# Rescheduling of the weight quantisation, its scales and coefficients, and the LayerNorm and softmax steps across the Vector, Pool, Scalar, Tensor and Sync streams

A Trainium2 kernel in raw Bass, reviewed for correctness before it was run.

## The reference

~~~python
import numpy as np
import jax
import jax.numpy as jnp
def _softmax(x, axis=-1):
    return jax.nn.softmax(x, axis=axis)
def _gelu(x):
    return jax.nn.gelu(x, approximate=True)
def _silu(x):
    return jax.nn.silu(x)
def _sigmoid(x):
    return jax.nn.sigmoid(x)
def _layernorm(x, axis=-1, eps=1e-05):
    m = jnp.mean(x, axis=axis, keepdims=True)
    v = jnp.var(x, axis=axis, keepdims=True)
    return (x - m) / jnp.sqrt(v + eps)
def _scatter_add(tgt, idx, src, axis=0):
    return tgt.at[idx].add(src)
def _segment_sum(src, seg, n):
    return jax.ops.segment_sum(src, seg, n)
kernel_name = 'mk_flamingo_gated_d1_seqx_r4_825e32'
def setup_inputs(seed: int=0):
    np.random.seed(seed)
    _w = jnp.asarray
    def _rec_inputs():
        import jax
        import jax.numpy as jnp
        _rk = jax.random.key(seed)
        x = 7.22e-05 + 1 * jax.random.normal(jax.random.fold_in(_rk, 1), (4, 512, 512), jnp.float32)
        _lenS = 512 - jax.random.randint(jax.random.fold_in(_rk, 7), (4,), 0, max(1, 512 // 4) + 1, jnp.int32)
        _lenS2 = 512 - jax.random.randint(jax.random.fold_in(_rk, 8), (4,), 0, max(1, 512 // 4) + 1, jnp.int32)
        _ctx_1024P = jax.random.normal(jax.random.fold_in(_rk, 11), (4, 16, 256), jnp.float32)
        _ctx_1024c = jax.random.dirichlet(jax.random.fold_in(_rk, 511), 0.3 * jnp.ones((16,), jnp.float32), (4, 512))
        _ctx_1024t = jnp.einsum('bsk,bkd->bsd', _ctx_1024c, _ctx_1024P)
        _ctx_1024t = _ctx_1024t * jax.lax.rsqrt(jnp.mean(jnp.square(_ctx_1024t)) + 1e-12) * 0.953939
        ctx_1024 = 2.81802e-05 + 1.00001 * (_ctx_1024t + 0.3 * jax.random.normal(jax.random.fold_in(_rk, 611), (4, 512, 256), jnp.float32))
        _g = jax.random.normal(jax.random.fold_in(_rk, 9001), (2, 1), jnp.float32)
        _g = jnp.sign(_g) * jnp.maximum(jnp.abs(_g), 1.0) + (_g == 0) * 1.0
        g_xattn = _g[0]
        g_ffn = _g[1]
        return (x, ctx_1024, g_xattn, g_ffn)
    x, ctx_1024, g_xattn, g_ffn = _rec_inputs()
    def _L0_xattn_setup():
        import jax, jax.numpy as jnp
        import numpy as np
        key = jax.random.key(seed)
        ks = jax.random.split(key, 6)
        B, L, N, C, D = (8, 128, 512, 256, 128)
        return {'teacher_logits': jax.random.normal(ks[0], (B, L, N), dtype=jnp.float32), 'teacher_features': jax.random.normal(ks[1], (B, N, C), dtype=jnp.float32), 'Wq': jax.random.normal(ks[2], (D, C), dtype=jnp.float32) * (1.0 / np.sqrt(C)), 'bq': jnp.zeros((D,), dtype=jnp.float32), 'Wk': jax.random.normal(ks[3], (D, C), dtype=jnp.float32) * (1.0 / np.sqrt(C)), 'bk': jnp.zeros((D,), dtype=jnp.float32)}
    _L0_xattn_all = _L0_xattn_setup()
    _L0_xattn_in = {k: v for k, v in _L0_xattn_all.items() if k in ('Wq', 'bq', 'Wk', 'bk')}
    del _L0_xattn_all
    def _L0_ffn_setup():
        import jax, jax.numpy as jnp
        import numpy as np
        D_MODEL = 512
        D_EXPERT = 2048
        EPS = 1e-08
        def ternary_quant(w):
            scale = jnp.mean(jnp.abs(w)) + EPS
            q = jnp.clip(jnp.round(w / scale), -1.0, 1.0) * scale
            return w + jax.lax.stop_gradient(q - w)
        key = jax.random.key(seed)
        k_x, k_up, k_gate, k_down = jax.random.split(key, 4)
        std_in = 1.0 / np.sqrt(D_MODEL)
        std_exp = 1.0 / np.sqrt(D_EXPERT)
        return {'x': jax.random.normal(k_x, (4, 512, D_MODEL), dtype=jnp.float32), 'W_up': jax.random.normal(k_up, (D_EXPERT, D_MODEL), dtype=jnp.float32) * std_in, 'W_gate': jax.random.normal(k_gate, (D_EXPERT, D_MODEL), dtype=jnp.float32) * std_in, 'W_down': jax.random.normal(k_down, (D_MODEL, D_EXPERT), dtype=jnp.float32) * std_exp}
    _L0_ffn_all = _L0_ffn_setup()
    _L0_ffn_in = {k: v for k, v in _L0_ffn_all.items() if k in ('W_up', 'W_gate', 'W_down')}
    del _L0_ffn_all
    return {'x': x, 'ctx_1024': ctx_1024, 'g_xattn': g_xattn, 'g_ffn': g_ffn, 'L0_xattn_Wq': _L0_xattn_in['Wq'], 'L0_xattn_bq': _L0_xattn_in['bq'], 'L0_xattn_Wk': _L0_xattn_in['Wk'], 'L0_xattn_bk': _L0_xattn_in['bk'], 'L0_ffn_W_up': _L0_ffn_in['W_up'], 'L0_ffn_W_gate': _L0_ffn_in['W_gate'], 'L0_ffn_W_down': _L0_ffn_in['W_down']}
def reference(x, ctx_1024, g_xattn, g_ffn, L0_xattn_Wq, L0_xattn_bq, L0_xattn_Wk, L0_xattn_bk, L0_ffn_W_up, L0_ffn_W_gate, L0_ffn_W_down):
    import jax
    import jax.numpy as jnp
    def _L0_xattn_ref(teacher_logits, teacher_features, Wq, bq, Wk, bk):
        import jax, jax.numpy as jnp
        import numpy as np
        query = jnp.einsum('bnc,dc->bnd', teacher_features, Wq) + bq
        key = jnp.einsum('bnc,dc->bnd', teacher_features, Wk) + bk
        energy = jnp.einsum('bnd,bmd->bnm', query, key)
        attention = jax.nn.softmax(energy, axis=-1)
        x_m = jnp.einsum('bln,bmn->blm', teacher_logits, attention)
        return x_m
    def _L0_ffn_ref(x, W_up, W_gate, W_down):
        import jax, jax.numpy as jnp
        import numpy as np
        D_MODEL = 512
        D_EXPERT = 2048
        EPS = 1e-08
        def ternary_quant(w):
            scale = jnp.mean(jnp.abs(w)) + EPS
            q = jnp.clip(jnp.round(w / scale), -1.0, 1.0) * scale
            return w + jax.lax.stop_gradient(q - w)
        wu = ternary_quant(W_up)
        wg = ternary_quant(W_gate)
        wd = ternary_quant(W_down)
        up = jnp.einsum('bsd,ed->bse', x, wu)
        gate = jnp.einsum('bsd,ed->bse', x, wg)
        hidden = jax.nn.silu(up) * gate
        return jnp.einsum('bse,de->bsd', hidden, wd)
    x = x + jnp.tanh(g_xattn[0]) * _L0_xattn_ref(_layernorm(x, axis=-1), ctx_1024, L0_xattn_Wq, L0_xattn_bq, L0_xattn_Wk, L0_xattn_bk)
    x = x + jnp.tanh(g_ffn[0]) * _L0_ffn_ref(_layernorm(x, axis=-1), L0_ffn_W_up, L0_ffn_W_gate, L0_ffn_W_down)
    return x
_drawn_inputs = setup_inputs
def setup_inputs(seed=0):
    import zlib
    import numpy as np
    out = dict(_drawn_inputs(seed))
    spreads = {'L0_xattn_bq': (0.0, 0.1), 'L0_xattn_bk': (0.0, 0.1)}
    factors = {}
    for name, (base, spread) in spreads.items():
        noise = np.random.default_rng([zlib.crc32(name.encode()), seed]).standard_normal(out[name].shape)
        drawn = base * np.exp(spread * noise) if base else spread * noise
        out[name] = jnp.asarray(drawn.astype(out[name].dtype))
    for name, factor in factors.items():
        out[name] = (out[name] * factor).astype(out[name].dtype)
    return out
~~~

## The kernel before

This version passed the check below.

~~~python
from contextlib import ExitStack
import concourse.bass as bass
from concourse import mybir
def gated_block_kernel(nc, x, xT, ctxT, wqkT, bqk, gates, wugT, wdT, out):
    F32, F16, BF16 = mybir.dt.float32, mybir.dt.float16, mybir.dt.bfloat16
    ALU, ACT, AX = mybir.AluOpType, mybir.ActivationFunctionType, mybir.AxisListType
    from concourse.bass_isa import ReduceOp
    ds = bass.ds
    P = 128
    NB, ROWS, DM = x.shape
    NC = ctxT.shape[2]
    KD = DM // P
    NT = ROWS // P
    NE = wdT.shape[1]
    WCOLS = NE * KD * P
    NABS = 4
    ACOLS = WCOLS // NABS
    TCH = WCOLS // (2 * NT)
    LN_EPS, Q_EPS = 1e-5, 1e-8
    XS = 2.0 ** 10
    HS = 2.0 ** -3
    assert (NB, NT, KD, NE) == (4, 4, 4, 16) and DM * XS * XS < 65504.0 ** 2 and DM * DM * HS < 65504.0
    stack = ExitStack()
    with stack:
        def sb(name, shape, dt=F32):
            return stack.enter_context(nc.sbuf_tensor(name, shape, dt))
        def sem(name):
            return stack.enter_context(nc.semaphore(name))
        x_sb = sb("x_sb", [P, NB * NT * DM])
        xt_sb = sb("xt_sb", [P, NT, KD, P])
        xh = sb("xh", [P, NB * KD * ROWS], F16)
        xl = sb("xl", [P, NB * KD * ROWS], F16)
        w_st = sb("w_st", [P, 2 * WCOLS])
        t_ug = sb("t_ug", [P, 2 * WCOLS], BF16)
        NCTX, NQK, NAT = NC * ROWS, ROWS, KD * ROWS
        shared = sb("shared", [P, NCTX + 2 * NQK + 2 * NAT + 2 * DM])
        o = 0
        ctx_sb = shared[:, o:o + NCTX]; o += NCTX
        q_sb = shared[:, o:o + NQK]; o += NQK
        k_sb = shared[:, o:o + NQK]; o += NQK
        AT0 = o; o += 2 * NAT
        p_sb = [shared[:, o + j * DM:o + (j + 1) * DM] for j in range(2)]
        t_d = shared[:, 0:WCOLS // 2].bitcast(BF16)
        o = AT0 + NAT
        a_sb = [shared[:, o + j * ROWS:o + (j + 1) * ROWS] for j in range(2)]; o += 2 * ROWS
        h_sb = [shared[:, o + j * ROWS:o + (j + 1) * ROWS] for j in range(2)]; o += 2 * ROWS
        hh = [shared[:, o + j * ROWS // 2:o + (j + 1) * ROWS // 2].bitcast(F16) for j in range(2)]; o += ROWS
        hl = [shared[:, o + j * ROWS // 2:o + (j + 1) * ROWS // 2].bitcast(F16) for j in range(2)]; o += ROWS
        x2n = [sb(f"x2n{j}", [P, DM]) for j in range(2)]
        below = sb("below", [P, TCH], BF16)
        wqk = sb("wqk", [P, NC, 2, P])
        bqk_sb = sb("bqk_sb", [P, 2])
        gate_sb = sb("gate_sb", [P, 2])
        tanh_sb = sb("tanh_sb", [P, 2])
        ident = sb("ident", [P, P])
        mhalf = sb("mhalf", [P, 1])
        mone = sb("mone", [P, 1])
        nmax = sb("nmax", [P, NT])
        zsum = sb("zsum", [P, NT])
        rz = sb("rz", [P, NT])
        st1, mv1 = sb("st1", [P, NT, 6]), sb("mv1", [P, NT, 2])
        st2, mv2 = sb("st2", [P, NT, 6]), sb("mv2", [P, NT, 2])
        ve1, r1, tr1, km1 = (sb(n, [P, NT]) for n in ("ve1", "r1", "tr1", "km1"))
        ve2, r2 = sb("ve2", [P, NT]), sb("r2", [P, NT])
        wabs = sb("wabs", [P, 3, NABS])
        wred = sb("wred", [P, 3, 4])
        scale = sb("scale", [P, 3])
        thr = sb("thr", [P, 3])
        nthr = sb("nthr", [P, 3])
        su = sb("su", [P, 1])
        kap0, kap = sb("kap0", [P, 1]), sb("kap", [P, 1])
        c0, c1, c_out = sb("c0", [P, 1]), sb("c1", [P, 1]), sb("c_out", [P, 1])
        bank = [stack.enter_context(nc.psum_tensor(f"bank{j}", [P, 512], F32)) for j in range(8)]
        ps_q, ps_k = bank[0], bank[1]
        ps_e = bank[2:4]
        ps_x = bank[4:6]
        ps_pt, ps_x2t = bank[6], bank[7]
        ps_up, ps_gate = [bank[0], bank[2]], [bank[1], bank[3]]
        ps_o = bank[4:8]
        d_qk, d_gate, d_ctx, d_x, d_out = (sem(n) for n in ("d_qk", "d_gate", "d_ctx", "d_x", "d_out"))
        d_xt = [sem(f"d_xt{i}") for i in range(NT)]
        d_w = [[sem(f"d_w{m}{c}") for c in range(NABS)] for m in range(3)]
        s_id, s_const, s_tanh, s_abs, s_red, s_thr, s_coef = (
            sem(n) for n in ("s_id", "s_const", "s_tanh", "s_abs", "s_red", "s_thr", "s_coef"))
        s_proj, s_e, s_pt, s_xm, s_x2t = (sem(n) for n in ("s_proj", "s_e", "s_pt", "s_xm", "s_x2t"))
        s_qk, s_exp, s_at, s_y, s_xh = (sem(n) for n in ("s_qk", "s_exp", "s_at", "s_y", "s_xh"))
        s_max, s_rz, s_pn, s_bs, s_ln1, s_x1, s_ln2, s_x2n, s_xl = (
            sem(n) for n in ("s_max", "s_rz", "s_pn", "s_bs", "s_ln1", "s_x1", "s_ln2", "s_x2n", "s_xl"))
        s_below, s_tug, s_td = sem("s_below"), sem("s_tug"), sem("s_td")
        s_pool, s_r1, s_r2 = sem("s_pool"), sem("s_r1"), sem("s_r2")
        s_up, s_gt, s_dn, s_bank = (sem(n) for n in ("s_up", "s_gt", "s_dn", "s_bank"))
        s_a, s_hh, s_h, s_hl, s_out = (sem(n) for n in ("s_a", "s_hh", "s_h", "s_hl", "s_out"))
        def x_tile(b, i):
            return x_sb[:, ds(b * (NT * DM) + i * DM, DM)]
        def at_batch(b):
            return shared[:, ds((b % 2) * NAT + AT0, NAT)].rearrange("p (k m) -> p k m", k=KD)
        def ln_batch(t, b):
            return t[:, ds(b * (KD * ROWS), KD * ROWS)].rearrange("p (k t) -> p k t", k=KD)
        def hold(eng, s, value):
            eng.wait_ge(s, value)
            eng.nop(nofuse=True)
        block = stack.enter_context(nc.Block())
        @block.sync
        def _(sp):
            sp.dma_start(wqk[:, :, :, :], wqkT).then_inc(d_qk, 16)
            sp.dma_start(bqk_sb[:, :], bqk).then_inc(d_qk, 16)
            def load_ctx(b):
                sp.dma_start(ctx_sb, ctxT[ds(b, 1)].rearrange("b p c r -> p (b c r)")).then_inc(d_ctx, 16)
            def load_xt(b, i):
                sp.dma_start(xt_sb[:, i, :, :],
                             xT[ds(b, 1), i].rearrange("b p k t -> p (b k) t")).then_inc(d_xt[i], 16)
            load_ctx(0)
            sp.dma_start(gate_sb[:, :], gates).then_inc(d_gate, 16)
            for i in range(NT):
                load_xt(0, i)
            for c in range(NABS):
                sp.dma_start(w_st[:, c * ACOLS:(c + 1) * ACOLS],
                             wugT[0][:, c * ACOLS:(c + 1) * ACOLS]).then_inc(d_w[0][c], 16)
            sp.wait_ge(s_proj, 2)
            load_ctx(1)
            for c in range(NABS):
                sp.dma_start(w_st[:, WCOLS + c * ACOLS:WCOLS + (c + 1) * ACOLS],
                             wugT[1][:, c * ACOLS:(c + 1) * ACOLS]).then_inc(d_w[1][c], 16)
            with sp.Fori(0, NB - 2) as b:
                sp.wait_ge(s_proj, b * 2 + 4)
                load_ctx(b + 2)
                for i in range(NT):
                    sp.wait_ge(s_xm, b * NT + i + 1)
                    load_xt(b + 1, i)
            sp.wait_ge(s_tug, NT * 2)
            for c in range(NABS):
                sp.dma_start(w_st[:, c * ACOLS:(c + 1) * ACOLS],
                             wdT.rearrange("p e n -> p (e n)")[:, c * ACOLS:(c + 1) * ACOLS]).then_inc(d_w[2][c], 16)
            for i in range(NT):
                sp.wait_ge(s_xm, (NB - 2) * NT + i + 1)
                load_xt(NB - 1, i)
            with sp.Fori(0, NB) as b:
                for j in range(NT):
                    sp.wait_ge(s_out, b * NT + j + 1)
                    sp.dma_start(out[ds(b, 1), j * P:(j + 1) * P, :].rearrange("b p n -> p (b n)"),
                                 x_tile(b, j)).then_inc(d_out, 16)
            sp.wait_ge(d_out, 16 * NB * NT)
        @block.gpsimd
        def _(pool):
            def load_x(b):
                if b > 0:
                    pool.wait_ge(d_x, 16 * b)
                pool.dma_start(x_sb[:, b * NT * DM:(b + 1) * NT * DM].rearrange("p (i n) -> p i n", i=NT),
                               x[b].rearrange("(i p) n -> p i n", p=P)).then_inc(d_x, 16)
            load_x(0)
            pool.memset(ident[:, :], 0.0).then_inc(s_id, 1)
            pool.memset(mhalf[:, :], -0.5).then_inc(s_const, 1)
            pool.memset(mone[:, :], -1.0).then_inc(s_const, 1)
            pool.wait_ge(s_id, 1)
            pool.affine_select(out=ident[:, :], in_=ident[:, :], compare_op=ALU.not_equal, fill=1.0, base=0,
                               pattern=[[-1, P]], channel_multiplier=1).then_inc(s_id, 1)
            reds = [0]
            def red(ins):
                reds[0] += 1
                ins.then_inc(s_red, 1)
                pool.wait_ge(s_red, reds[0])
            def weight_scale(m):
                pool.wait_ge(s_abs, NABS * (m + 1))
                red(pool.tensor_tensor(wred[:, m, 0:2], wabs[:, m, 0:2], wabs[:, m, 2:4], ALU.add))
                red(pool.tensor_tensor(wred[:, m, 2:3], wred[:, m, 0:1], wred[:, m, 1:2], ALU.add))
                red(pool.partition_all_reduce(wred[:, m, 3:4], wred[:, m, 2:3], P, ReduceOp.add))
                red(pool.tensor_scalar(scale[:, m:m + 1], wred[:, m, 3:4], 1.0 / (P * WCOLS), Q_EPS, ALU.mult, ALU.add))
                red(pool.tensor_scalar(thr[:, m:m + 1], scale[:, m:m + 1], 0.5, 0.0, ALU.mult, ALU.add))
                pool.tensor_scalar(nthr[:, m:m + 1], scale[:, m:m + 1], -0.5, 0.0, ALU.mult, ALU.add).then_inc(s_thr, 1)
            CH = 5
            def rstd1(b, i):
                n = (b * NT + i) * CH
                hold(pool, s_ln1, b * NT + i + 1)
                pool.tensor_scalar(ve1[:, i:i + 1], mv1[:, i, 1:2], LN_EPS, 1.0, ALU.add, ALU.mult).then_inc(s_pool, 1)
                hold(pool, s_pool, n + 1)
                pool.tensor_tensor(r1[:, i:i + 1], ve1[:, i:i + 1], mhalf[:, :], ALU.pow).then_inc(s_pool, 1)
                hold(pool, s_pool, n + 2)
                pool.tensor_tensor(tr1[:, i:i + 1], r1[:, i:i + 1], tanh_sb[:, 0:1], ALU.mult).then_inc(s_pool, 1)
                hold(pool, s_pool, n + 3)
                pool.tensor_scalar(km1[:, i:i + 1], mv1[:, i, 0:1], tr1[:, i:i + 1], -1.0, ALU.mult, ALU.mult)\
                    .then_inc(s_r1, 1)
            def rstd2(b, i):
                n = (b * NT + i) * CH + 3
                hold(pool, s_ln2, b * NT + i + 1)
                pool.tensor_scalar(ve2[:, i:i + 1], mv2[:, i, 1:2], LN_EPS, XS ** -2, ALU.add, ALU.mult)\
                    .then_inc(s_pool, 1)
                hold(pool, s_pool, n + 1)
                pool.tensor_tensor(r2[:, i:i + 1], ve2[:, i:i + 1], mhalf[:, :], ALU.pow).then_inc(s_pool, 1)
                hold(pool, s_pool, n + 2)
                pool.nop().then_inc(s_r2, 1)
            load_x(1)
            pool.wait_ge(s_tanh, 1)
            pool.wait_ge(s_const, 2)
            def attention(b, first=False, last=False):
                for i in range(NT):
                    rstd1(b, i)
                    rstd2(b, i)
                    if first and i == 1:
                        weight_scale(0)
                        load_x(2)
                if first:
                    weight_scale(1)
                    load_x(3)
                if last:
                    weight_scale(2)
            attention(0, first=True)
            with pool.Fori(1, NB - 1) as b:
                attention(b)
            attention(NB - 1, last=True)
            red(pool.tensor_scalar(kap0[:, :], scale[:, 0:1], XS / HS, 0.0, ALU.mult, ALU.add))
            red(pool.tensor_tensor(kap[:, :], kap0[:, :], mone[:, :], ALU.pow))
            pool.tensor_scalar(su[:, :], scale[:, 0:1], 1.0 / XS, 0.0, ALU.mult, ALU.add).then_inc(s_coef, 1)
            red(pool.tensor_tensor(c0[:, :], scale[:, 0:1], scale[:, 1:2], ALU.mult))
            red(pool.tensor_scalar(c1[:, :], scale[:, 2:3], c0[:, :], 1.0 / HS, ALU.mult, ALU.mult))
            pool.tensor_tensor(c_out[:, :], c1[:, :], tanh_sb[:, 1:2], ALU.mult).then_inc(s_coef, 1)
        @block.tensor
        def _(pe):
            def project(b):
                pe.wait_ge(d_ctx, (b + 1) * 16)
                for m, ps in enumerate((ps_q, ps_k)):
                    for c in range(NC):
                        last = pe.matmul(ps[:, :], wqk[:, c, m, :], ctx_sb[:, c * ROWS:(c + 1) * ROWS],
                                         start=(c == 0), stop=(c == NC - 1))
                    last.then_inc(s_proj, 1)
            def energy(b, i):
                if i == 0:
                    pe.wait_ge(s_qk, b * 2 + 2)
                if i >= 2:
                    pe.wait_ge(s_exp, b * NT + i - 1)
                pe.matmul(ps_e[i % 2][:, :], q_sb[:, i * P:(i + 1) * P], k_sb, start=True, stop=True).then_inc(s_e, 1)
            def transpose_p(b, i):
                pe.wait_ge(s_pn, b * NT + i + 1)
                pe.wait_ge(s_at, b * NT + i)
                for k in range(KD):
                    last = pe.transpose(ps_pt[:, k * P:(k + 1) * P], p_sb[i % 2][:, k * P:(k + 1) * P], ident[:, :])
                last.then_inc(s_pt, 1)
            def mix(b, i):
                if i == 0:
                    pe.wait_ge(s_at, b * NT + NT)
                pe.wait_ge(d_xt[i], (b + 1) * 16)
                if not (isinstance(b, int) and b * NT + i < 2):
                    pe.wait_ge(s_x1, b * NT + i - 1)
                at = at_batch(b)
                for k in range(KD):
                    last = pe.matmul(ps_x[i % 2][:, :], xt_sb[:, i, k, :], at[:, k, :],
                                     start=(k == 0), stop=(k == KD - 1))
                last.then_inc(s_xm, 1)
            def transpose_x(g):
                g, i = g
                pe.wait_ge(s_x2n, g + 1)
                pe.wait_ge(s_xl, g)
                for k in range(KD):
                    last = pe.transpose(ps_x2t[:, k * P:(k + 1) * P], x2n[i % 2][:, k * P:(k + 1) * P], ident[:, :])
                last.then_inc(s_x2t, 1)
            pe.wait_ge(d_qk, 32)
            pe.wait_ge(s_id, 2)
            project(0)
            energy(0, 0)
            energy(0, 1)
            for i in range(NT):
                transpose_p(0, i)
                if i + 2 < NT:
                    energy(0, i + 2)
            def attention(b, first=False, last=False):
                if not last:
                    project(b + 1)
                for i in range(NT):
                    mix(b, i)
                    if not (first and i == 0):
                        transpose_x((b * NT + i - 1, i - 1))
                    if not last:
                        if i == 0:
                            energy(b + 1, 0)
                            energy(b + 1, 1)
                        else:
                            transpose_p(b + 1, i - 1)
                        if i in (1, 2):
                            energy(b + 1, i + 1)
                if not last:
                    transpose_p(b + 1, NT - 1)
            attention(0, first=True)
            with pe.Fori(1, NB - 1) as b:
                attention(b)
            attention(NB - 1, last=True)
            def up_gate(b, e, par, free=True):
                if free:
                    pe.wait_ge(s_h, b * NE + e - 1)
                hi, lo = ln_batch(xh, b), ln_batch(xl, b)
                for m, (ps, done) in enumerate(((ps_up, s_up), (ps_gate, s_gt))):
                    for k in range(KD):
                        w = t_ug[:, ds(e * (KD * P) + (m * WCOLS + k * P), P)]
                        pe.matmul(ps[par][:, :], w, hi[:, k, :], start=(k == 0), stop=False)
                        last = pe.matmul(ps[par][:, :], w, lo[:, k, :], start=False, stop=(k == KD - 1))
                    last.then_inc(done, 1)
            def down(b, e, par, first=False, last=False, head=False):
                if head:
                    pe.wait_ge(s_td, e + 1)
                pe.wait_ge(s_hl, b * NE + e + 1)
                w = t_d[:, ds(e * DM, DM)]
                for j in range(NT):
                    if first and not head:
                        pe.wait_ge(s_out, b * NT + j - (NT - 1))
                    pe.matmul(ps_o[j][:, :], hh[par][:, j * P:(j + 1) * P], w, start=first, stop=False)
                    ins = pe.matmul(ps_o[j][:, :], hl[par][:, j * P:(j + 1) * P], w, start=False, stop=last)
                    if last:
                        ins.then_inc(s_bank, 1)
                    elif j == NT - 1:
                        ins.then_inc(s_dn, 1)
            def ffn(b, head=False, tail=False):
                up_gate(b, 1, 1, free=not head)
                down(b, 0, 0, first=True, head=head)
                with pe.Fori(1, NE // 2) as r:
                    up_gate(b, r * 2, 0)
                    down(b, r * 2 - 1, 1, head=head)
                    up_gate(b, r * 2 + 1, 1)
                    down(b, r * 2, 0, head=head)
                if not tail:
                    up_gate(b + 1, 0, 0)
                down(b, NE - 1, 1, last=True, head=head)
            up_gate(0, 0, 0, free=False)
            transpose_x((NB * NT - 1, NT - 1))
            pe.wait_ge(s_xl, NB * NT)
            ffn(0, head=True)
            with pe.Fori(1, NB - 1) as b:
                ffn(b)
            ffn(NB - 1, tail=True)
        @block.scalar
        def _(act):
            def sum_abs(m, c):
                act.wait_ge(d_w[m][c], 16)
                cols = slice((m % 2) * WCOLS + c * ACOLS, (m % 2) * WCOLS + (c + 1) * ACOLS)
                junk = t_d[:, c * ACOLS:(c + 1) * ACOLS] if m == 2 else t_ug[:, cols]
                act.activation(junk, w_st[:, cols], ACT.Abs, accum_out=wabs[:, m, c:c + 1]).then_inc(s_abs, 1)
            def bias_qk(b):
                for m, (ps, sbuf) in enumerate(((ps_q, q_sb), (ps_k, k_sb))):
                    if m == 0 and not (isinstance(b, int) and b == 0):
                        act.wait_ge(s_e, b * NT)
                    act.wait_ge(s_proj, b * 2 + m + 1)
                    act.activation(sbuf, ps[:, :], ACT.Identity, bias=bqk_sb[:, m:m + 1]).then_inc(s_qk, 1)
            def exp_row(b, i):
                if not (isinstance(b, int) and b * NT + i < 2):
                    act.wait_ge(s_pt, b * NT + i - 1)
                act.wait_ge(s_max, b * NT + i + 1)
                act.activation(p_sb[i % 2], ps_e[i % 2][:, :], ACT.Exp, bias=nmax[:, i:i + 1],
                               accum_out=zsum[:, i:i + 1]).then_inc(s_exp, 1)
            def copy_at(b, i):
                act.wait_ge(s_pt, b * NT + i + 1)
                act.activation(at_batch(b)[:, :, i * P:(i + 1) * P],
                               ps_pt[:, :].rearrange("p (k m) -> p k m", k=KD), ACT.Copy).then_inc(s_at, 1)
            def scale_mix(b, i):
                act.wait_ge(s_xm, b * NT + i + 1)
                act.wait_ge(s_r1, b * NT + i + 1)
                act.activation(ps_x[i % 2][:, :], ps_x[i % 2][:, :], ACT.Identity, bias=km1[:, i:i + 1],
                               scale=tr1[:, i:i + 1]).then_inc(s_y, 1)
            def high_x(b, i, g):
                act.wait_ge(s_x2t, g + 1)
                act.activation(ln_batch(xh, b)[:, :, i * P:(i + 1) * P],
                               ps_x2t[:, :].rearrange("p (k t) -> p k t", k=KD), ACT.Copy).then_inc(s_xh, 1)
            act.wait_ge(d_gate, 16)
            act.activation(tanh_sb[:, :], gate_sb[:, :], ACT.Tanh).then_inc(s_tanh, 1)
            act.wait_ge(d_qk, 32)
            bias_qk(0)
            exp_row(0, 0)
            exp_row(0, 1)
            for i in range(NT):
                copy_at(0, i)
                if i + 2 < NT:
                    exp_row(0, i + 2)
            def attention(b, first=False, last=False):
                if not last:
                    bias_qk(b + 1)
                for i in range(NT):
                    scale_mix(b, i)
                    if i == 0 and not first:
                        high_x(b - 1, NT - 1, b * NT - 1)
                    if i > 0:
                        high_x(b, i - 1, b * NT + i - 1)
                    if not last:
                        if i == 0:
                            exp_row(b + 1, 0)
                            exp_row(b + 1, 1)
                        else:
                            copy_at(b + 1, i - 1)
                        if i in (1, 2):
                            exp_row(b + 1, i + 1)
                    if first:
                        sum_abs(i // 2, 2 * (i % 2))
                        sum_abs(i // 2, 2 * (i % 2) + 1)
                    if last:
                        sum_abs(2, i)
                if not last:
                    copy_at(b + 1, NT - 1)
            attention(0, first=True)
            with act.Fori(1, NB - 1) as b:
                attention(b)
            attention(NB - 1, last=True)
            high_x(NB - 1, NT - 1, NB * NT - 1)
            def silu(b, e, par, head=False):
                act.wait_ge(s_up, b * NE + e + 1)
                if not head:
                    act.wait_ge(s_h, b * NE + e - 1)
                act.activation(a_sb[par], ps_up[par][:, :], ACT.Silu, scale=su[:, :]).then_inc(s_a, 1)
            def high_h(b, e, par, head=False):
                act.wait_ge(s_h, b * NE + e + 1)
                if isinstance(e, int) and e == 1 and not head:
                    act.wait_ge(s_bank, b * NT)
                elif isinstance(e, int) and e == 0 and not head:
                    act.wait_ge(s_dn, b * (NE - 1))
                elif not isinstance(e, int):
                    act.wait_ge(s_dn, b * (NE - 1) + e - 1)
                act.activation(hh[par], h_sb[par], ACT.Copy).then_inc(s_hh, 1)
            def ffn(b, head=False):
                for e in range(2):
                    silu(b, e, e, head)
                    high_h(b, e, e, head)
                with act.Fori(1, NE // 2) as r:
                    for e in range(2):
                        silu(b, r * 2 + e, e)
                        high_h(b, r * 2 + e, e)
            act.wait_ge(s_coef, 2)
            ffn(0, head=True)
            with act.Fori(1, NB) as b:
                ffn(b)
        @block.vector
        def _(dve):
            belows = [0]
            def row_max(b, i):
                dve.wait_ge(s_e, b * NT + i + 1)
                dve.tensor_reduce(nmax[:, i:i + 1], ps_e[i % 2][:, :], AX.X, ALU.max, negate=True).then_inc(s_max, 1)
            def norm_p(b, i):
                hold(dve, s_exp, b * NT + i + 1)
                dve.reciprocal(rz[:, i:i + 1], zsum[:, i:i + 1]).then_inc(s_rz, 1)
                hold(dve, s_rz, b * NT + i + 1)
                dve.tensor_scalar(p_sb[i % 2], p_sb[i % 2], rz[:, i:i + 1], None, ALU.mult).then_inc(s_pn, 1)
            def stats1(b, i):
                if i == 0:
                    dve.wait_ge(d_x, (b + 1) * 16)
                dve.bn_stats(st1[:, i, :], x_tile(b, i)).then_inc(s_bs, 1)
                hold(dve, s_bs, (b * NT + i) * 2 + 1)
                dve.bn_aggr(mv1[:, i, :], st1[:, i, :]).then_inc(s_ln1, 1)
            def make_x1(b, i):
                hold(dve, s_y, b * NT + i + 1)
                dve.tensor_tensor(x_tile(b, i), ps_x[i % 2][:, :], x_tile(b, i), ALU.add).then_inc(s_x1, 1)
                hold(dve, s_x1, b * NT + i + 1)
                dve.bn_stats(st2[:, i, :], x_tile(b, i)).then_inc(s_bs, 1)
                hold(dve, s_bs, (b * NT + i) * 2 + 2)
                dve.bn_aggr(mv2[:, i, :], st2[:, i, :]).then_inc(s_ln2, 1)
            def norm_x1(b, i):
                if not (isinstance(b, int) and b * NT + i < 2):
                    dve.wait_ge(s_x2t, b * NT + i - 1)
                hold(dve, s_r2, b * NT + i + 1)
                dve.tensor_scalar(x2n[i % 2][:, :], x_tile(b, i), mv2[:, i, 0:1], r2[:, i:i + 1],
                                  ALU.subtract, ALU.mult).then_inc(s_x2n, 1)
            def low_x(b, i, g):
                hold(dve, s_xh, g + 1)
                cols = slice(i * P, (i + 1) * P)
                dve.tensor_tensor(ln_batch(xl, b)[:, :, cols], ps_x2t[:, :].rearrange("p (k t) -> p k t", k=KD),
                                  ln_batch(xh, b)[:, :, cols], ALU.subtract).then_inc(s_xl, 1)
            def ternary(dst, src, th, nth, n, count, done, at):
                hold(dve, done, at)
                dve.tensor_scalar(below[:, 0:n], src, nth, None, ALU.is_lt).then_inc(s_below, 1)
                hold(dve, s_below, count)
                dve.scalar_tensor_tensor(dst, src, th, below[:, 0:n], ALU.is_gt, ALU.subtract).then_inc(done, 1)
            def ternary_ug(chunk, m):
                ternary(t_ug[:, ds(chunk * TCH, TCH)], w_st[:, ds(chunk * TCH, TCH)],
                        thr[:, ds(m, 1)], nthr[:, ds(m, 1)], TCH, chunk + 1, s_tug, chunk)
            row_max(0, 0)
            row_max(0, 1)
            for i in range(NT):
                norm_p(0, i)
                if i + 2 < NT:
                    row_max(0, i + 2)
            def attention(b, first=False, last=False):
                for i in range(NT):
                    stats1(b, i)
                    make_x1(b, i)
                    if i == 0 and not first:
                        low_x(b - 1, NT - 1, b * NT - 1)
                    if i > 0:
                        low_x(b, i - 1, b * NT + i - 1)
                    if not last:
                        if i == 0:
                            row_max(b + 1, 0)
                            row_max(b + 1, 1)
                        norm_p(b + 1, i)
                        if i in (1, 2):
                            row_max(b + 1, i + 1)
                    if not first:
                        ternary_ug(b * NT + i, b // 2)
                    elif i >= 2:
                        if i == 2:
                            dve.wait_ge(s_thr, 1)
                        ternary_ug(2 * i - 4, 0)
                        ternary_ug(2 * i - 3, 0)
                    norm_x1(b, i)
            attention(0, first=True)
            dve.wait_ge(s_thr, 2)
            with dve.Fori(1, NB - 1) as b:
                attention(b)
            attention(NB - 1, last=True)
            low_x(NB - 1, NT - 1, NB * NT - 1)
            def make_h(b, e, par, head=False):
                if not head:
                    dve.wait_ge(s_hh, b * NE + e - 1)
                dve.wait_ge(s_gt, b * NE + e + 1)
                hold(dve, s_a, b * NE + e + 1)
                dve.scalar_tensor_tensor(h_sb[par], a_sb[par], kap[:, :], ps_gate[par][:, :],
                                         ALU.mult, ALU.mult).then_inc(s_h, 1)
            def low_h(b, e, par):
                hold(dve, s_hh, b * NE + e + 1)
                dve.tensor_tensor(hl[par], h_sb[par], hh[par], ALU.subtract).then_inc(s_hl, 1)
            def ternary_d(e):
                ternary(t_d[:, ds(e * DM, DM)], w_st[:, ds(e * DM, DM)], thr[:, 2:3], nthr[:, 2:3], DM,
                        e + (NB * NT + 1), s_td, e)
            def ffn(b, head=False):
                for e in range(2):
                    make_h(b, e, e, head)
                    if head:
                        ternary_d(e)
                    low_h(b, e, e)
                with dve.Fori(1, NE // 2) as r:
                    for e in range(2):
                        make_h(b, r * 2 + e, e)
                        if head:
                            ternary_d(r * 2 + e)
                        low_h(b, r * 2 + e, e)
                for j in range(NT):
                    hold(dve, s_bank, b * NT + j + 1)
                    dve.scalar_tensor_tensor(x_tile(b, j), ps_o[j][:, :], c_out[:, :], x_tile(b, j),
                                             ALU.mult, ALU.add).then_inc(s_out, 1)
            dve.wait_ge(s_coef, 2)
            dve.wait_ge(s_thr, 3)
            ffn(0, head=True)
            with dve.Fori(1, NB) as b:
                ffn(b)
def kernel(x, ctx_1024, g_xattn, g_ffn, L0_xattn_Wq, L0_xattn_bq, L0_xattn_Wk, L0_xattn_bk,
           L0_ffn_W_up, L0_ffn_W_gate, L0_ffn_W_down):
    import numpy as np
    import concourse.bacc as bacc
    from concourse.bass_utils import run_bass_kernel_spmd
    P = 128
    f = np.ascontiguousarray
    x, ctx = np.asarray(x), np.asarray(ctx_1024)
    NB, T, D = x.shape
    C = ctx.shape[2]
    E = L0_ffn_W_up.shape[0]
    def in_chunks(w):
        return np.asarray(w).reshape(E // P, P, D // P, P).transpose(3, 0, 2, 1).reshape(P, -1)
    wqk = np.stack([np.asarray(L0_xattn_Wq).T, np.asarray(L0_xattn_Wk).T], 1)
    arrays = {
        "x": f(x),
        "xT": f(x.reshape(NB, T // P, P, D // P, P).transpose(0, 1, 4, 3, 2)),
        "ctxT": f(ctx.reshape(NB, T, C // P, P).transpose(0, 3, 2, 1)),
        "wqkT": f(wqk.reshape(C // P, P, 2, P).transpose(1, 0, 2, 3)),
        "bqk": f(np.stack([np.asarray(L0_xattn_bq), np.asarray(L0_xattn_bk)], 1)),
        "gates": f(np.broadcast_to(np.stack([np.asarray(g_xattn)[0], np.asarray(g_ffn)[0]])[None, :], (P, 2))),
        "wugT": f(np.stack([in_chunks(L0_ffn_W_up), in_chunks(L0_ffn_W_gate)])),
        "wdT": f(np.asarray(L0_ffn_W_down).T.reshape(E // P, P, D).transpose(1, 0, 2)),
    }
    nc = bacc.Bacc("TRN2", target_bir_lowering=False, num_devices=1)
    aps = [nc.dram_tensor(f"in_{n}", a.shape, mybir.dt.from_np(a.dtype), kind="ExternalInput").ap()
           for n, a in arrays.items()]
    out = nc.dram_tensor("out", (NB, T, D), mybir.dt.float32, kind="ExternalOutput").ap()
    gated_block_kernel(nc, *aps, out)
    r = run_bass_kernel_spmd(nc, [{f"in_{n}": a for n, a in arrays.items()}], core_ids=[0])
    return r.results[0]["out"]
~~~

## The change

The change shortens the critical path by spreading weight quantisation over the kernel. W_up is ternarised during the two middle attention batches, and W_gate and W_down are ternarised slice by slice inside the first FFN batch, just ahead of the matmuls that use them. `norm_x1` and `norm_p` move one step later, so the Vector engine does not stall on Pool or Scalar results. The abs-sums of W_gate move to the last attention batch, the up-scale coefficients are computed early, and the Tensor engine waits per gate slice on `s_tug`.

~~~diff
--- before.py
+++ after.py
@@ -3,9 +3,8 @@
 from concourse import mybir
 def gated_block_kernel(nc, x, xT, ctxT, wqkT, bqk, gates, wugT, wdT, out):
     F32, F16, BF16 = mybir.dt.float32, mybir.dt.float16, mybir.dt.bfloat16
     ALU, ACT, AX = mybir.AluOpType, mybir.ActivationFunctionType, mybir.AxisListType
-    from concourse.bass_isa import ReduceOp
     ds = bass.ds
     P = 128
     NB, ROWS, DM = x.shape
     NC = ctxT.shape[2]
@@ -85,9 +84,9 @@
         s_proj, s_e, s_pt, s_xm, s_x2t = (sem(n) for n in ("s_proj", "s_e", "s_pt", "s_xm", "s_x2t"))
         s_qk, s_exp, s_at, s_y, s_xh = (sem(n) for n in ("s_qk", "s_exp", "s_at", "s_y", "s_xh"))
         s_max, s_rz, s_pn, s_bs, s_ln1, s_x1, s_ln2, s_x2n, s_xl = (
             sem(n) for n in ("s_max", "s_rz", "s_pn", "s_bs", "s_ln1", "s_x1", "s_ln2", "s_x2n", "s_xl"))
-        s_below, s_tug, s_td = sem("s_below"), sem("s_tug"), sem("s_td")
+        s_below, s_below_d, s_tug, s_td = (sem(n) for n in ("s_below", "s_below_d", "s_tug", "s_td"))
         s_pool, s_r1, s_r2 = sem("s_pool"), sem("s_r1"), sem("s_r2")
         s_up, s_gt, s_dn, s_bank = (sem(n) for n in ("s_up", "s_gt", "s_dn", "s_bank"))
         s_a, s_hh, s_h, s_hl, s_out = (sem(n) for n in ("s_a", "s_hh", "s_h", "s_hl", "s_out"))
         def x_tile(b, i):
@@ -126,15 +125,15 @@
                 load_ctx(b + 2)
                 for i in range(NT):
                     sp.wait_ge(s_xm, b * NT + i + 1)
                     load_xt(b + 1, i)
+            for i in range(NT):
+                sp.wait_ge(s_xm, (NB - 2) * NT + i + 1)
+                load_xt(NB - 1, i)
             sp.wait_ge(s_tug, NT * 2)
             for c in range(NABS):
                 sp.dma_start(w_st[:, c * ACOLS:(c + 1) * ACOLS],
                              wdT.rearrange("p e n -> p (e n)")[:, c * ACOLS:(c + 1) * ACOLS]).then_inc(d_w[2][c], 16)
-            for i in range(NT):
-                sp.wait_ge(s_xm, (NB - 2) * NT + i + 1)
-                load_xt(NB - 1, i)
             with sp.Fori(0, NB) as b:
                 for j in range(NT):
                     sp.wait_ge(s_out, b * NT + j + 1)
                     sp.dma_start(out[ds(b, 1), j * P:(j + 1) * P, :].rearrange("b p n -> p (b n)"),
@@ -146,15 +145,16 @@
                 if b > 0:
                     pool.wait_ge(d_x, 16 * b)
                 pool.dma_start(x_sb[:, b * NT * DM:(b + 1) * NT * DM].rearrange("p (i n) -> p i n", i=NT),
                                x[b].rearrange("(i p) n -> p i n", p=P)).then_inc(d_x, 16)
-            load_x(0)
             pool.memset(ident[:, :], 0.0).then_inc(s_id, 1)
             pool.memset(mhalf[:, :], -0.5).then_inc(s_const, 1)
             pool.memset(mone[:, :], -1.0).then_inc(s_const, 1)
             pool.wait_ge(s_id, 1)
             pool.affine_select(out=ident[:, :], in_=ident[:, :], compare_op=ALU.not_equal, fill=1.0, base=0,
                                pattern=[[-1, P]], channel_multiplier=1).then_inc(s_id, 1)
+            pool.wait_ge(d_ctx, 16)
+            load_x(0)
             reds = [0]
             def red(ins):
                 reds[0] += 1
                 ins.then_inc(s_red, 1)
@@ -162,9 +162,9 @@
             def weight_scale(m):
                 pool.wait_ge(s_abs, NABS * (m + 1))
                 red(pool.tensor_tensor(wred[:, m, 0:2], wabs[:, m, 0:2], wabs[:, m, 2:4], ALU.add))
                 red(pool.tensor_tensor(wred[:, m, 2:3], wred[:, m, 0:1], wred[:, m, 1:2], ALU.add))
-                red(pool.partition_all_reduce(wred[:, m, 3:4], wred[:, m, 2:3], P, ReduceOp.add))
+                red(pool.partition_all_reduce(wred[:, m, 3:4], wred[:, m, 2:3], P, bass.bass_isa.ReduceOp.add))
                 red(pool.tensor_scalar(scale[:, m:m + 1], wred[:, m, 3:4], 1.0 / (P * WCOLS), Q_EPS, ALU.mult, ALU.add))
                 red(pool.tensor_scalar(thr[:, m:m + 1], scale[:, m:m + 1], 0.5, 0.0, ALU.mult, ALU.add))
                 pool.tensor_scalar(nthr[:, m:m + 1], scale[:, m:m + 1], -0.5, 0.0, ALU.mult, ALU.add).then_inc(s_thr, 1)
             CH = 5
@@ -195,22 +195,23 @@
                 for i in range(NT):
                     rstd1(b, i)
                     rstd2(b, i)
                     if first and i == 1:
-                        weight_scale(0)
                         load_x(2)
+                    if last and i == 1:
+                        weight_scale(1)
                 if first:
-                    weight_scale(1)
                     load_x(3)
+                    weight_scale(0)
+                    red(pool.tensor_scalar(kap0[:, :], scale[:, 0:1], XS / HS, 0.0, ALU.mult, ALU.add))
+                    red(pool.tensor_tensor(kap[:, :], kap0[:, :], mone[:, :], ALU.pow))
+                    pool.tensor_scalar(su[:, :], scale[:, 0:1], 1.0 / XS, 0.0, ALU.mult, ALU.add).then_inc(s_coef, 1)
                 if last:
                     weight_scale(2)
             attention(0, first=True)
             with pool.Fori(1, NB - 1) as b:
                 attention(b)
             attention(NB - 1, last=True)
-            red(pool.tensor_scalar(kap0[:, :], scale[:, 0:1], XS / HS, 0.0, ALU.mult, ALU.add))
-            red(pool.tensor_tensor(kap[:, :], kap0[:, :], mone[:, :], ALU.pow))
-            pool.tensor_scalar(su[:, :], scale[:, 0:1], 1.0 / XS, 0.0, ALU.mult, ALU.add).then_inc(s_coef, 1)
             red(pool.tensor_tensor(c0[:, :], scale[:, 0:1], scale[:, 1:2], ALU.mult))
             red(pool.tensor_scalar(c1[:, :], scale[:, 2:3], c0[:, :], 1.0 / HS, ALU.mult, ALU.mult))
             pool.tensor_tensor(c_out[:, :], c1[:, :], tanh_sb[:, 1:2], ALU.mult).then_inc(s_coef, 1)
         @block.tensor
@@ -281,13 +282,15 @@
             attention(0, first=True)
             with pe.Fori(1, NB - 1) as b:
                 attention(b)
             attention(NB - 1, last=True)
-            def up_gate(b, e, par, free=True):
+            def up_gate(b, e, par, free=True, head=False):
                 if free:
                     pe.wait_ge(s_h, b * NE + e - 1)
                 hi, lo = ln_batch(xh, b), ln_batch(xl, b)
                 for m, (ps, done) in enumerate(((ps_up, s_up), (ps_gate, s_gt))):
+                    if head and m == 1:
+                        pe.wait_ge(s_tug, e + (WCOLS // TCH + 1))
                     for k in range(KD):
                         w = t_ug[:, ds(e * (KD * P) + (m * WCOLS + k * P), P)]
                         pe.matmul(ps[par][:, :], w, hi[:, k, :], start=(k == 0), stop=False)
                         last = pe.matmul(ps[par][:, :], w, lo[:, k, :], start=False, stop=(k == KD - 1))
@@ -306,19 +309,19 @@
                         ins.then_inc(s_bank, 1)
                     elif j == NT - 1:
                         ins.then_inc(s_dn, 1)
             def ffn(b, head=False, tail=False):
-                up_gate(b, 1, 1, free=not head)
+                up_gate(b, 1, 1, free=not head, head=head)
                 down(b, 0, 0, first=True, head=head)
                 with pe.Fori(1, NE // 2) as r:
-                    up_gate(b, r * 2, 0)
+                    up_gate(b, r * 2, 0, head=head)
                     down(b, r * 2 - 1, 1, head=head)
-                    up_gate(b, r * 2 + 1, 1)
+                    up_gate(b, r * 2 + 1, 1, head=head)
                     down(b, r * 2, 0, head=head)
                 if not tail:
                     up_gate(b + 1, 0, 0)
                 down(b, NE - 1, 1, last=True, head=head)
-            up_gate(0, 0, 0, free=False)
+            up_gate(0, 0, 0, free=False, head=True)
             transpose_x((NB * NT - 1, NT - 1))
             pe.wait_ge(s_xl, NB * NT)
             ffn(0, head=True)
             with pe.Fori(1, NB - 1) as b:
@@ -383,12 +386,12 @@
                             copy_at(b + 1, i - 1)
                         if i in (1, 2):
                             exp_row(b + 1, i + 1)
                     if first:
-                        sum_abs(i // 2, 2 * (i % 2))
-                        sum_abs(i // 2, 2 * (i % 2) + 1)
+                        sum_abs(0, i)
                     if last:
-                        sum_abs(2, i)
+                        sum_abs(1 + i // 2, 2 * (i % 2))
+                        sum_abs(1 + i // 2, 2 * (i % 2) + 1)
                 if not last:
                     copy_at(b + 1, NT - 1)
             attention(0, first=True)
             with act.Fori(1, NB - 1) as b:
@@ -416,15 +419,14 @@
                 with act.Fori(1, NE // 2) as r:
                     for e in range(2):
                         silu(b, r * 2 + e, e)
                         high_h(b, r * 2 + e, e)
-            act.wait_ge(s_coef, 2)
+            act.wait_ge(s_coef, 1)
             ffn(0, head=True)
             with act.Fori(1, NB) as b:
                 ffn(b)
         @block.vector
         def _(dve):
-            belows = [0]
             def row_max(b, i):
                 dve.wait_ge(s_e, b * NT + i + 1)
                 dve.tensor_reduce(nmax[:, i:i + 1], ps_e[i % 2][:, :], AX.X, ALU.max, negate=True).then_inc(s_max, 1)
             def norm_p(b, i):
@@ -455,24 +457,38 @@
                 hold(dve, s_xh, g + 1)
                 cols = slice(i * P, (i + 1) * P)
                 dve.tensor_tensor(ln_batch(xl, b)[:, :, cols], ps_x2t[:, :].rearrange("p (k t) -> p k t", k=KD),
                                   ln_batch(xh, b)[:, :, cols], ALU.subtract).then_inc(s_xl, 1)
-            def ternary(dst, src, th, nth, n, count, done, at):
+            def ternary(dst, src, th, nth, n, done, at):
+                below_done = s_below_d if done is s_td else s_below
                 hold(dve, done, at)
-                dve.tensor_scalar(below[:, 0:n], src, nth, None, ALU.is_lt).then_inc(s_below, 1)
-                hold(dve, s_below, count)
+                dve.tensor_scalar(below[:, 0:n], src, nth, None, ALU.is_lt).then_inc(below_done, 1)
+                hold(dve, below_done, at + 1)
                 dve.scalar_tensor_tensor(dst, src, th, below[:, 0:n], ALU.is_gt, ALU.subtract).then_inc(done, 1)
-            def ternary_ug(chunk, m):
+            def ternary_up(chunk):
                 ternary(t_ug[:, ds(chunk * TCH, TCH)], w_st[:, ds(chunk * TCH, TCH)],
-                        thr[:, ds(m, 1)], nthr[:, ds(m, 1)], TCH, chunk + 1, s_tug, chunk)
+                        thr[:, 0:1], nthr[:, 0:1], TCH, s_tug, chunk)
+            def ternary_gate(e):
+                ternary(t_ug[:, ds(e * DM + WCOLS, DM)], w_st[:, ds(e * DM + WCOLS, DM)],
+                        thr[:, 1:2], nthr[:, 1:2], DM, s_tug, e + WCOLS // TCH)
+            def ternary_down(e):
+                ternary(t_d[:, ds(e * DM, DM)], w_st[:, ds(e * DM, DM)], thr[:, 2:3], nthr[:, 2:3], DM, s_td, e)
             row_max(0, 0)
             row_max(0, 1)
             for i in range(NT):
                 norm_p(0, i)
                 if i + 2 < NT:
                     row_max(0, i + 2)
             def attention(b, first=False, last=False):
                 for i in range(NT):
+                    if i > 0:
+                        norm_x1(b, i - 1)
+                        if not last:
+                            norm_p(b + 1, i - 1)
+                    elif not first:
+                        norm_x1_of_last(b)
+                    if not (first or last):
+                        ternary_up(b * NT + (i - NT))
                     stats1(b, i)
                     make_x1(b, i)
                     if i == 0 and not first:
                         low_x(b - 1, NT - 1, b * NT - 1)
@@ -481,24 +497,23 @@
                     if not last:
                         if i == 0:
                             row_max(b + 1, 0)
                             row_max(b + 1, 1)
-                        norm_p(b + 1, i)
                         if i in (1, 2):
                             row_max(b + 1, i + 1)
-                    if not first:
-                        ternary_ug(b * NT + i, b // 2)
-                    elif i >= 2:
-                        if i == 2:
-                            dve.wait_ge(s_thr, 1)
-                        ternary_ug(2 * i - 4, 0)
-                        ternary_ug(2 * i - 3, 0)
-                    norm_x1(b, i)
+                        if i == NT - 1:
+                            norm_p(b + 1, i)
+            def norm_x1_of_last(b):
+                norm_x1(b - 1, NT - 1)
             attention(0, first=True)
-            dve.wait_ge(s_thr, 2)
+            dve.wait_ge(s_thr, 1)
             with dve.Fori(1, NB - 1) as b:
                 attention(b)
             attention(NB - 1, last=True)
+            norm_x1(NB - 1, NT - 1)
+            dve.wait_ge(s_thr, 2)
+            ternary_gate(0)
+            ternary_gate(1)
             low_x(NB - 1, NT - 1, NB * NT - 1)
             def make_h(b, e, par, head=False):
                 if not head:
                     dve.wait_ge(s_hh, b * NE + e - 1)
@@ -508,29 +523,30 @@
                                          ALU.mult, ALU.mult).then_inc(s_h, 1)
             def low_h(b, e, par):
                 hold(dve, s_hh, b * NE + e + 1)
                 dve.tensor_tensor(hl[par], h_sb[par], hh[par], ALU.subtract).then_inc(s_hl, 1)
-            def ternary_d(e):
-                ternary(t_d[:, ds(e * DM, DM)], w_st[:, ds(e * DM, DM)], thr[:, 2:3], nthr[:, 2:3], DM,
-                        e + (NB * NT + 1), s_td, e)
             def ffn(b, head=False):
-                for e in range(2):
-                    make_h(b, e, e, head)
-                    if head:
-                        ternary_d(e)
-                    low_h(b, e, e)
-                with dve.Fori(1, NE // 2) as r:
-                    for e in range(2):
-                        make_h(b, r * 2 + e, e)
-                        if head:
-                            ternary_d(r * 2 + e)
-                        low_h(b, r * 2 + e, e)
+                def pair(e0, end=False):
+                    for j in range(2):
+                        e = e0 + j
+                        make_h(b, e, j, head and isinstance(e0, int) and e0 == 0)
+                        low_h(b, e, j)
+                        if head and not (end and j == 1):
+                            ternary_down(e + 1)
+                        if head and not end:
+                            ternary_gate(e + 2)
+                pair(0)
+                with dve.Fori(1, NE // 2 - 1) as r:
+                    pair(r * 2)
+                pair(NE - 2, end=True)
                 for j in range(NT):
                     hold(dve, s_bank, b * NT + j + 1)
+                    if head and j == 0:
+                        dve.wait_ge(s_coef, 2)
                     dve.scalar_tensor_tensor(x_tile(b, j), ps_o[j][:, :], c_out[:, :], x_tile(b, j),
                                              ALU.mult, ALU.add).then_inc(s_out, 1)
-            dve.wait_ge(s_coef, 2)
             dve.wait_ge(s_thr, 3)
+            ternary_down(0)
             ffn(0, head=True)
             with dve.Fori(1, NB) as b:
                 ffn(b)
 def kernel(x, ctx_1024, g_xattn, g_ffn, L0_xattn_Wq, L0_xattn_bq, L0_xattn_Wk, L0_xattn_bk,
~~~

## The check

The check is the build for the chip, then a run in the instruction-level simulator with its race detector on. The run must end, and the outputs must be finite and agree with the reference within bounds. The ways it can end:

A. it passes
B. a data race: two accesses to the same memory (SBUF, PSUM or DRAM) that nothing orders, a PSUM bank conflict among them
C. a semaphore race: a wait that different increments can meet, or an increment or clear that is not ordered with a wait and can change what the wait sees
D. deadlock or hang: instructions wait on each other for ever, whether the build finds the cycle, the simulator stops, or the run times out
E. NaN or inf turns up in an output or on the way
F. wrong values: finite, but they differ from the reference by more than the check allows
G. a read of memory that was never written or still holds another tile's data, or an access out of bounds
H. the build refuses the kernel: no space, an operand or instruction that the hardware rules do not allow, or a check of the builder such as low-precision accumulation
I. the chip stops the program with an error

## The review, before the run

Constants: NB=4, NT=4, NE=16, DM=512, WCOLS=8192, TCH=1024, so `WCOLS // TCH` is 8.

**Quantisation counts.**
- `ternary_up(b * NT + (i - NT))` runs chunks 0..7 over b=1,2, leaving `s_tug` and `s_below` at 8.
- Gates 0 and 1 run before the FFN. `pair(0)` makes 2,3 and the loop r=1..6 makes 4..15, so `s_tug` ends at 24.
- `ternary_down(0)` runs before the FFN. The pairs make 1..15, and the last is skipped by `end and j == 1`.
- `hold(dve, below_done, at + 1)` matches both streams: e+9 for gate, e+1 for down.
- PE's `s_tug >= e + 9` is exactly gate(e). Gate(e+2) and down(e+1) follow `low_h(e)`, before PE needs them for `up_gate(e+2)` and `down(e+1)`. No cycle.

**Scales.**
- `s_abs` reaches 4 in batch 0, 8 after i=1 of the last batch, and 12 after i=3. This matches `NABS * (m + 1)`.
- Pool's wait for 8 comes after `rstd2(3,1)`. ACT needs nothing later from Pool to get there.
- The Python counter `reds` stays valid because no `red` sits in the Pool loop.
- `kap` is ordered by its `s_red` wait and the later `s_thr >= 3`, `su` by `s_coef >= 1`, and `c_out` by `s_coef >= 2`.

**Attention reordering.**
- `norm_x1(b-1, 3)` now opens batch b. `transpose_x` for g=4b-1 comes after `mix(b,0)` and finds it done. Column 3 of `r2` and `mv2`, which it reads, is rewritten no earlier than in `make_x1(b, 3)`.
- `norm_p(b+1, i-1)` still precedes the matching `transpose_p`, and `exp_row` waits on `s_pt`. `s_rz` and `s_bs` keep their order.
- `s_thr >= 1` after batch 0 depends on nothing later on DVE.

**Memory reuse.**
- W_down overwrites `w_st` only after `s_tug >= 8`; the gate half stays intact.
- `sum_abs(1, ...)` junk in `t_ug` precedes the gate writes through `s_thr >= 2`.
- Junk in `t_d` covers ctx, q, k and `at[0]`, all dead in batch 3.
- FFN use of banks 0–7 keeps its earlier ordering.
- Pool's `d_ctx >= 16` can only be met by the first context load, because the second follows `s_proj >= 2`.

**Least trusted: `below`.** One `[P, TCH]` scratch tile serves both ternary streams. Its protection against reuse is `hold(dve, done, at)`: wait until the previous `scalar_tensor_tensor` has finished reading `below`, then overwrite it. That worked when each run of ternaries used one semaphore. Now the streams interleave and each waits only on its own `done`.

Take e=0 in `pair(0)`. `ternary_down(1)` ends with a `scalar_tensor_tensor` that reads `below[:, 0:512]` and increments `s_td` to 2. Next, `ternary_gate(2)` does `hold(dve, s_tug, 10)`, which gate(1) met long ago. Its `tensor_scalar` then writes the same 512 columns. No wait covers `s_td >= 2` between them. `s_below_d >= 2` orders only the two writes, not the read against the second write.

The pattern repeats for e=0..13. It also appears earlier: `ternary_down(0)` holds on `s_td >= 0`, which always passes, while gate(1) read `below` two DVE instructions before. The intervening `low_x` waits on `s_xh >= 16`, which descends from `norm_x1(3,3)`, issued before gate(1). In the other direction, gate(e+2) to down(e+2), the chain through `make_h`, ACT and `low_h` does order the pair.

The Trainium skill's page "VectorE: DVE Perf Modes" says the drain between Vector operations does not replace a semaphore for a read after a write. It does not settle write-after-read, and streaming order may keep the values right. The old code nevertheless spent a wait on precisely this hazard, and nothing else in it leaves a close same-engine reuse unguarded. The remaining doubt is whether the detector accepts program order here.

**Numerics and build.** The arithmetic is unchanged. `bass.bass_isa.ReduceOp` is only a different path to the enum.

Chances: A 39, B 51, C 2, D 3, E 0.5, F 1.5, G 0.5, H 2, I 0.5.

Forecast: B

## The result

The version failed with a data race.

~~~text
RaceCondition: Single-core race (core 0)
WRITE(below) without proper synchronization with prior op READ(below) which is DVE instruction #179, but this WRITE is only synchronized with DVE instructions through #178.
Prior Instruction I-2615 : DVE TensorScalarPtr out=[dt.bfloat16@t_ug_set+8704:[[16384, 128], [1, 512]]] in=[dt.float32@w_st_set+8704:[[16384, 128], [1, 512]], dt.float32@thr_set+1:[[3, 128], [1, 1]], dt.bfloat16@below_set:[[1024, 128], [1, 512]]] op0=AluOpType.is_gt reverse0=False op1=AluOpType.subtract reverse1=False apply_transpose=False is_tensor_scalar_addr=False is_scalar_tensor_tensor=True is_tensor_tensor_scan=False negate_second_output=False  update:S[s_tug]++1
Current Instruction I-2622 : DVE TensorScalarPtr out=[dt.bfloat16@below_set:[[1024, 128], [1, 512]]] in=[dt.float32@w_st_set:[[16384, 128], [1, 512]], dt.float32@nthr_set+2:[[3, 128], [1, 1]]] op0=AluOpType.is_lt reverse0=False op1=AluOpType.bypass reverse1=False apply_transpose=False is_tensor_scalar_addr=False is_scalar_tensor_tensor=False is_tensor_tensor_scan=False negate_second_output=False  update:S[s_below_d]++1
~~~

## The repair

A later version passed the same check. Against the failing version:

~~~diff
--- before.py
+++ after.py
@@ -460,14 +460,16 @@
                                   ln_batch(xh, b)[:, :, cols], ALU.subtract).then_inc(s_xl, 1)
             def ternary(dst, src, th, nth, n, done, at):
                 below_done = s_below_d if done is s_td else s_below
-                hold(dve, done, at)
-                dve.tensor_scalar(below[:, 0:n], src, nth, None, ALU.is_lt).then_inc(below_done, 1)
+                col = n if done is s_td else 0
+                tmp = below[:, col:col + n]
+                dve.tensor_scalar(tmp, src, nth, None, ALU.is_lt).then_inc(below_done, 1)
                 hold(dve, below_done, at + 1)
-                dve.scalar_tensor_tensor(dst, src, th, below[:, 0:n], ALU.is_gt, ALU.subtract).then_inc(done, 1)
+                dve.scalar_tensor_tensor(dst, src, th, tmp, ALU.is_gt, ALU.subtract).then_inc(done, 1)
             def ternary_up(chunk):
                 ternary(t_ug[:, ds(chunk * TCH, TCH)], w_st[:, ds(chunk * TCH, TCH)],
                         thr[:, 0:1], nthr[:, 0:1], TCH, s_tug, chunk)
             def ternary_gate(e):
+                hold(dve, s_tug, e + WCOLS // TCH)
                 ternary(t_ug[:, ds(e * DM + WCOLS, DM)], w_st[:, ds(e * DM + WCOLS, DM)],
                         thr[:, 1:2], nthr[:, 1:2], DM, s_tug, e + WCOLS // TCH)
             def ternary_down(e):
~~~

## Which parts matter

Each of these was run through the same check:

- only the part of the repair at lines 463 to 466 (from `hold(dve, done, at)`) of the failing version: failed with a data race, as before
- only the part of the repair at lines 471 to 471 (from `ternary(t_ug[:, ds(e * DM + WCOLS, DM)], w_st[:, ds(e * DM + WCOLS, DM`) of the failing version: failed with a data race, as before

## Why

**The fault.** Every ternary step uses one scratch tile, `below`, in two instructions. A `tensor_scalar` writes it, then a `scalar_tensor_tensor` reads it. The guard against overwriting it too early is `hold(dve, done, at)`, which waits for the previous step counted on the same semaphore.

The change lets steps that count on `s_tug` and steps that count on `s_td` follow one another closely. Each step then waits only for its own kind, while both use `below[:, 0:n]`.

**The reported pair.** In code order the Vector engine runs:

- `ternary_gate(0)`
- `ternary_gate(1)`
- `low_x(NB - 1, NT - 1, NB * NT - 1)`
- `dve.wait_ge(s_thr, 3)`
- `ternary_down(0)`

The prior instruction writes `t_ug_set+8704`. Since 8704 = 8192 + 512, that is gate slice 1, and it is the read of `below`. The current instruction reads `w_st_set` at offset 0 with `nthr_set+2` and updates `s_below_d`. That is `ternary_down(0)`, writing the same 512 columns.

**Which waits lie between the two:**

- `ternary_down(0)` holds on `s_td` ≥ 0, which is always true.
- `s_thr` ≥ 3 comes from Pool. Pool needs `s_abs` = 12, and the Scalar steps behind that depend on nothing the Vector engine does from `ternary_gate(0)` on.
- `low_x` holds on `s_xh` ≥ 16. That chain runs through Scalar's `high_x`, the last `transpose_x` and `norm_x1(3, 3)`. On the Tensor engine, `up_gate(0, 0, 0, free=False, head=True)` precedes that transpose and waits for `s_tug` ≥ 9, which is gate 0. Gate 1 would need 10.
- Gate 1's own hold on `s_below` ≥ 10 covers its first instruction only.

So the latest Vector instruction known to be finished is gate 1's `tensor_scalar`, and the reader comes right after it. This fits "only synchronized with DVE instructions through #178" with the read at #179. The matching of #178 to that `tensor_scalar` is inferred from the code.

The older version was covered at this point. Its last `norm_x1` followed the last `ternary_ug`, so the same `s_xh` wait implied that the read had finished. The change moved `norm_x1(NB - 1, NT - 1)` ahead of the gate steps.

The same gap exists inside `pair`, where `ternary_gate(e + 2)` directly follows `ternary_down(e + 1)`. The printed message does not report it.

**The repair.** `col = n if done is s_td else 0` gives the down steps columns 512–1023 and the gate steps columns 0–511. Gate and down steps no longer share bytes; the up steps still use columns 0–1023, but the holds of the last attention batch lie between them and the first gate or down step. This is a cure, since there is nothing left to order between them.

The same hunk deletes the general `hold(dve, done, at)`, so reuse within one kind needs other cover:

- Up chunks are separated by the holds in `stats1` and `make_x1`.
- Down steps are separated by `low_h`, whose `s_hh` wait descends from a `make_h` issued after the previous down step.
- Later gate steps have the same cover.
- Gates 0 and 1 run back to back with nothing between. The new `hold(dve, s_tug, e + WCOLS // TCH)` in `ternary_gate` serves them.

**The partial runs.** The column split, with the old hold deleted as in that hunk, still raced alone. Its message is not shown; by the code, the open pair is gate 0's read against gate 1's write. The new hold alone also raced. It repeats the wait already inside `ternary`, so it changes nothing.

Both parts are therefore needed as written, the second because the first removed the old hold. Splitting the columns while keeping the old hold should suffice (not run).

## On a chip

Whether a chip would give wrong values here is open; no run shows it. The Trainium skill's page "VectorE: DVE Perf Modes" describes a drain between Vector instructions but adds that a next instruction which is not held starts earlier, and the stale data it measured came from reads after writes. Here a later instruction of the same engine overwrites what an earlier one reads, a case that page does not measure.

## The review in hindsight

The review chose B and named the cause. The deciding step was to ask what `hold(dve, done, at)` protects once two semaphores share one tile: "Now the streams interleave and each waits only on its own `done`."

It put the `pair(0)` site first, but it also named the pair that the tool reported: "`ternary_down(0)` holds on `s_td >= 0`, which always passes, while gate(1) read `below` two DVE instructions before."

One step was incomplete. It said the `s_xh >= 16` wait "descends from `norm_x1(3,3)`, issued before gate(1)". That chain also passes the Tensor engine's wait for `s_tug` ≥ 9 in `up_gate(0, 0, 0, free=False, head=True)`, so it covers gate 0 as well. Gate 1 needs 10, so the conclusion stands, but only by one count.

The 39 given to A rested on whether the detector accepts program order on one engine. The result shows that it does not for these two Vector instructions.

## What to carry to other kernels

When a change interleaves two streams that share a scratch tile, check that the wait before each write covers the last reader from either stream, not only the reader counted on the stream's own semaphore. This race detector does not accept program order between two Vector instructions as cover for a write after a read. Moving an unrelated instruction can also remove cover: a chain of waits through other engines does not vouch for an instruction issued after every one whose increments the chain waits on. When a repair separates the buffers and drops the old wait, look again at back-to-back reuse within each stream.
